# A change to a kernel

A Trainium2 kernel in Tile. Each change is traced through the code before it is run; then its result is given, and at the end why.

## The inputs

The reference program's inputs, by name, type and shape:

~~~text
x: float32 [32, 112, 256]
ctx_1024: float32 [32, 375, 256]
L0_attn_W_qkv: float32 [256, 768]
L0_attn_W_out: float32 [256, 256]
L0_xattn_Wq: float32 [256, 256]
L0_xattn_Wkv: float32 [256, 512]
L0_xattn_Wo: float32 [256, 256]
L0_xattn_rel_bias: float32 [32, 16]
L0_ffn_router_w: float32 [8, 256]
L0_ffn_gate_w: float32 [8, 256, 512]
L0_ffn_gate_b: float32 [8, 512]
L0_ffn_up_w: float32 [8, 256, 512]
L0_ffn_up_b: float32 [8, 512]
L0_ffn_down_w: float32 [8, 512, 256]
L0_ffn_down_b: float32 [8, 256]
~~~

## The kernel

This version passes the check below. Parts that the changes do not touch are left out, as marked.

~~~python
from contextlib import ExitStack
from functools import partial
import numpy as np
import concourse.bass as bass
import concourse.tile as tile
from concourse import mybir
from concourse.masks import make_identity
from concourse._compat import with_exitstack
F32 = mybir.dt.float32
I32 = mybir.dt.int32
AF = mybir.ActivationFunctionType
ALU = mybir.AluOpType
AX = mybir.AxisListType
PSUM = bass.MemoryType.PSUM
DRAM = bass.MemoryType.DRAM
B, S, D = 32, 112, 256
H, DH = 16, 16
K = 375
WINDOW = 64
NBUCKET = 32
E, FF = 8, 512
P = 128
GB = 4
NG = B // GB
GT = GB * S
KC = 125
NKC = K // KC
NC2 = D // P
NFC = FF // P
NREL = S + K - 1
MASKED = -1.0e30
FAR = 3.0e38
EPS = 1e-5
NX = 5
NWARM = 24
LAG = 4
CAP = B * S
EARLY = 6
NFIRST = 10
NPAIR = 14
NHALF = 15
NT = NPAIR + NHALF
NB = 2 * NPAIR + NHALF
TOK = B * S
ROW = D + 1 + E
NONE = E * CAP
IN_ORDER = {mybir.EngineType.PE, mybir.EngineType.DVE, mybir.EngineType.Activation}
FILLS = 28
WROW = NC2 * FF * 2 + NFC * D + 2 * NFC
def _bucket(rel):
    n = abs(rel)
    starts = (12, 16, 23, 32, 46, 64, 91)
    b = n if n < 8 else 8 + sum(n >= s for s in starts)
    return b + (16 if rel > 0 else 0)
def _one_hot_buckets():
    t = np.zeros((NBUCKET, NREL), np.float32)
    for j in range(NREL):
        t[_bucket(K - 1 - j), j] = 1.0
    return t
def _head_parity():
    odd = (np.arange(P) // DH) % 2
    return np.stack([1 - odd, odd], 1).astype(np.float32)
# ... lines 63 to 80 left out
):
    nc = tc.nc
    const = ctx.enter_context(tc.tile_pool(name="const", bufs=1))
    resid = ctx.enter_context(tc.tile_pool(name="resid", bufs=1))
    slots = ctx.enter_context(tc.tile_pool(name="slots", bufs=1, space=DRAM))
    xs = {}
    taken = resid.tile([P, E], F32, name="taken")
    xslots = slots.tile([NONE + 1, ROW], F32, name="xslots")
    def load_x(g):
        xs[g] = resid.tile([S, GB, D], F32, tag="x", name=f"x{g}", bufs=NX)
        nc.sync.dma_start(xs[g], x[g * GB:(g + 1) * GB].rearrange("b s d -> s b d"))
    load_x(0)
    ident = const.tile([P, P], F32, name="ident")
    make_identity(nc, ident)
    par = const.tile([P, 2], F32, name="par")
    nc.sync.dma_start(par, parity)
    loose = {}
    def pool_order():
        traced = nc.cur_bb.bb.instructions
        mark, before_these, these, group = traced[-1], [], [], None
        def queue():
# ... lines 102 to 106 left out
            for ins in traced[k:]:
# ... lines 108 to 113 left out
                for other in before_these:
                    tc.add_manual_dep(
# ... lines 116 to 122 left out
    keep = ctx.enter_context(tc.tile_pool(name="keep", bufs=1))
    small = ctx.enter_context(tc.tile_pool(name="small", bufs=3))
    dram = ctx.enter_context(tc.tile_pool(name="dram", bufs=1, space=DRAM))
    ps_sc = ctx.enter_context(tc.tile_pool(name="ps_sc", bufs=4, space=PSUM))
    ps_tr = ctx.enter_context(tc.tile_pool(name="ps_tr", bufs=2, space=PSUM))
    ps_pj = ctx.enter_context(tc.tile_pool(name="ps_pj", bufs=2, space=PSUM))
    def whole(name, shape, pattern, base=0, channel=0):
        i = keep.tile(shape, I32, tag="whole", name=f"{name}_i")
        nc.gpsimd.iota(i, pattern=pattern, base=base, channel_multiplier=channel)
        f = keep.tile(shape, F32, name=name)
        nc.gpsimd.tensor_copy(f, i)
        return f
    def over(v, shape, axis):
        return v.unsqueeze(axis).to_broadcast(shape)
    def row_of(ap):
        return bass.IndirectOffsetOnAxis(ap=ap, axis=0)
    with ExitStack() as att, ExitStack() as own_att:
        wpool = att.enter_context(tc.tile_pool(name="wpool", bufs=1))
        one = att.enter_context(tc.tile_pool(name="one", bufs=1))
        two = att.enter_context(tc.tile_pool(name="two", bufs=2))
        selfp = own_att.enter_context(tc.tile_pool(name="selfp", bufs=1, side="right"))
        def weight(name, ap, n, pool=wpool):
            t = pool.tile([P, NC2, n], F32, tag=name, name=name)
            nc.sync.dma_start(t, ap.rearrange("(c p) n -> p c n", p=P))
            return t
        w_qkv_sb = weight("w_qkv_sb", w_qkv, 3 * D, selfp)
        w_out_sb = weight("w_out_sb", w_out, D, selfp)
        hot = two.tile([NBUCKET, NREL], F32, tag="ct", name="hot")
        nc.sync.dma_start(hot, one_hot)
        rb = wpool.tile([NBUCKET, H], F32, name="rb")
# ... lines 153 to 156 left out
        rw_sb = keep.tile([P, NC2, 32], F32, name="rw_sb")
        db_sb = keep.tile([64, D], F32, name="db_sb")
        gates_sb = keep.tile([S, 2, 2, 32], F32, name="gates_sb")
# ... lines 160 to 166 left out
        neghalf = keep.tile([S, GB], F32, name="neghalf")
        nc.gpsimd.memset(neghalf, -0.5)
        normed = {}
        def first_norm():
            xg = xs[0]
            st = small.tile([S, GB, nc.vector.BN_STATS_DIM], F32, tag="st", name="st_first")
            mv = small.tile([S, GB, nc.vector.BN_AGGR_DIM], F32, tag="mv", name="mv_first")
            rstd = small.tile([S, GB], F32, tag="rstd", name="rstd_first")
            shift = small.tile([S, GB], F32, tag="shift", name="shift_first")
            xn = selfp.tile([S, GB, D], F32, tag="xn", name="xn_first")
            pairs = slice(0, 2), slice(2, 4)
            for two_ in pairs:
                for b in range(GB)[two_]:
                    nc.vector.bn_stats(out=st[:, b, :], in_=xg[:, b, :])
                    nc.vector.bn_aggr(out=mv[:, b, :], in_=st[:, b, :])
                nc.gpsimd.tensor_scalar(rstd[:, two_], mv[:, two_, 1], EPS, None, op0=ALU.add)
                nc.gpsimd.tensor_tensor(
                    rstd[:, two_], rstd[:, two_], neghalf[:, two_], op=ALU.pow
                )
            for two_ in pairs:
                nc.vector.scalar_tensor_tensor(
                    shift[:, two_], mv[:, two_, 0], -1.0, rstd[:, two_],
                    op0=ALU.mult, op1=ALU.mult,
                )
                even, odd = range(GB)[two_]
                nc.scalar.activation(
                    xn[:, even, :], xg[:, even, :], AF.Identity,
                    bias=shift[:, even:even + 1], scale=rstd[:, even:even + 1],
                )
                nc.vector.tensor_scalar(
                    xn[:, odd, :], xg[:, odd, :], rstd[:, odd:odd + 1], shift[:, odd:odd + 1],
                    op0=ALU.mult, op1=ALU.add,
                )
            normed[0, 1] = [xn]
        warm = ps_pj.tile([P, P], F32, tag="pj", name="warm")
        for _ in range(NWARM):
            nc.tensor.matmul(warm, ident, ident, start=True, stop=True)
        first_norm()
        wmask = selfp.tile([S, S], F32, name="wmask")
        nc.gpsimd.memset(wmask, 0.0)
        nc.gpsimd.affine_select(
            out=wmask, in_=wmask, compare_op=ALU.is_ge, fill=MASKED,
            base=0, pattern=[[-1, S]], channel_multiplier=1,
        )
        nc.gpsimd.affine_select(
            out=wmask, in_=wmask, compare_op=ALU.is_gt, fill=MASKED,
            base=WINDOW, pattern=[[1, S]], channel_multiplier=-1,
        )
        before = keep.tile([S, E, E], F32, name="before")
        nc.gpsimd.memset(before, 1.0)
        nc.gpsimd.affine_select(
            out=before, in_=before, compare_op=ALU.is_gt, fill=0.0,
            base=0, pattern=[[1, E], [-1, E]], channel_multiplier=0,
        )
        earlier = keep.tile([S, S], F32, name="earlier")
        nc.gpsimd.memset(earlier, 1.0)
        nc.gpsimd.affine_select(
            out=earlier, in_=earlier, compare_op=ALU.is_gt, fill=0.0,
            base=0, pattern=[[1, S]], channel_multiplier=-1,
        )
        ones = keep.tile([S, P], F32, name="ones")
# ... lines 228 to 230 left out
        zeros = wpool.tile([P, ROW], F32, name="zeros")
# ... lines 232 to 236 left out
        bias = wpool.tile([S, H, K], F32, name="bias")
        def spread_bias():
            vps = ps_pj.tile([P, 512], F32, tag="pj", name="vps")
            nc.tensor.matmul(vps[:H, :NREL], rb, hot, start=True, stop=True)
            by_rel = two.tile([H, NREL], F32, tag="ct", name="by_rel")
            nc.vector.tensor_copy(by_rel, vps[:H, :NREL])
            by_rel_d = dram.tile([H, NREL], F32, name="by_rel_d")
# ... lines 244 to 252 left out
        def follow(ins, others, reason):
            for other in others:
                tc.add_manual_dep(
                    ins, other.name,
                    mybir.DependencyInfo(mybir.DependencyClass.Sync, mybir.DependencyReason.DATA),
                    reason=reason,
                )
        def padded(name, rows, n, pool=wpool):
            t = pool.tile([rows, n, H, 2 * DH], F32, name=name)
            nc.gpsimd.memset(t, 0.0)
            nc.gpsimd.memset(t[:, :, :, DH:DH + 1], 1.0)
            return t
        v_self = padded("v_self", S, GB, selfp)
        outs = [one.tile([P, 2, 2, NC2, P], F32, name=f"outs{i}") for i in range(2)]
        for t in outs:
            nc.gpsimd.memset(t[:, :, :, :, S:], 1.0)
        v_cross = [padded(f"v_cross{i}", KC, NKC) for i in range(2)]
        self_in, cross_q, keys, turned, avs = {}, {}, {}, {}, {}
        def norm(g, n):
            xg = xs[g]
            st = small.tile([S, GB, nc.vector.BN_STATS_DIM], F32, tag="st", name=f"st{g}_{n}")
            mv = small.tile([S, GB, nc.vector.BN_AGGR_DIM], F32, tag="mv", name=f"mv{g}_{n}")
            rstd = small.tile([S, GB], F32, tag="rstd", name=f"rstd{g}_{n}")
            shift = small.tile([S, GB], F32, tag="shift", name=f"shift{g}_{n}")
            tag, width = ("xr", ROW) if n == 3 else ("xn", D)
            xn = (keep if n == 3 else selfp).tile([S, GB, width], F32, tag=tag, name=f"xn{g}_{n}")
            for b in range(GB):
                nc.vector.bn_stats(out=st[:, b, :], in_=xg[:, b, :])
                nc.vector.bn_aggr(out=mv[:, b, :], in_=st[:, b, :])
            nc.gpsimd.tensor_scalar(rstd, mv[:, :, 1], EPS, None, op0=ALU.add)
            nc.gpsimd.tensor_tensor(rstd, rstd, neghalf, op=ALU.pow)
            nc.gpsimd.tensor_tensor(shift, mv[:, :, 0], rstd, op=ALU.mult)
            nc.gpsimd.tensor_scalar(shift, shift, -1.0, None, op0=ALU.mult)
            normed[g, n] = xn, rstd, shift
        def scale(g, n, b2):
            xn, rstd, shift = normed[g, n][:3]
            for b in (2 * b2, 2 * b2 + 1):
                nc.scalar.activation(
                    xn[:, b, :D], xs[g][:, b, :], AF.Identity,
                    bias=shift[:, b:b + 1], scale=rstd[:, b:b + 1],
                )
            if b2 == 1:
                normed[g, n] = [xn]
        def norm_t(g, n, c):
            if c == 0:
                normed[g, n].append(keep.tile([P, NC2, GT], F32, tag="xnT", name=f"xnT{g}_{n}"))
            xn, xnT = normed[g, n]
            tp = ps_pj.tile([P, GB, S], F32, tag="pj", name=f"tp{g}_{n}_{c}")
            for b in range(GB):
                nc.tensor.transpose(tp[:, b, :], xn[:, b, c * P:(c + 1) * P], ident[:S, :S])
            nc.scalar.copy(xnT[:, c, :], tp.rearrange("p b s -> p (b s)"))
        def project(ps, w, xT):
            for k in range(NC2):
                nc.tensor.matmul(ps, w[:, k, :], xT[:, k, :], start=(k == 0), stop=(k == NC2 - 1))
        def by_parity(dst, ps):
            for p in range(2):
                nc.scalar.mul(dst[:, p, :], ps, par[:, p:p + 1])
        def self_q(g, c):
            q = selfp.tile([P, GT], F32, tag=f"q_self{c}", name=f"q_self{g}_{c}")
            ps = ps_pj.tile([P, GT], F32, tag="pj", name=f"qps{g}_{c}")
            project(ps, w_qkv_sb[:, :, c * P:(c + 1) * P], normed[g, 1][1])
            nc.scalar.mul(q, ps, DH ** -0.5)
            self_in[g, c] = [q]
        def self_k(g, c):
            k = selfp.tile([P, 2, GT], F32, tag=f"k_self{c}", name=f"k_self{g}_{c}")
            ps = ps_pj.tile([P, GT], F32, tag="pj", name=f"kps{g}_{c}")
            project(ps, w_qkv_sb[:, :, D + c * P:D + (c + 1) * P], normed[g, 1][1])
            by_parity(k, ps)
            self_in[g, c].append(k)
        def heads(v):
            return v.rearrange("q (h d) -> q h d", d=DH)
        def self_v(g, b2):
            xnT = normed[g, 1][1]
            ps = ps_pj.tile([S, 2, D], F32, tag="pj", name=f"vps{g}_{b2}")
            for i in range(2):
                b = 2 * b2 + i
                for k in range(NC2):
                    nc.tensor.matmul(
# ... lines 331 to 333 left out
            nc.scalar.copy(
                v_self[:, 2 * b2:2 * b2 + 2, :, 0:DH],
                ps.rearrange("q i (h d) -> q i h d", d=DH),
            )
        def cross_queries(g, c):
            if c == 0:
                cross_q[g] = two.tile([P, NC2, 2, GT], F32, tag="q_cross", name=f"q_cross{g}")
            ps = ps_pj.tile([P, GT], F32, tag="pj", name=f"q2ps{g}_{c}")
            project(ps, wq_sb[:, :, c * P:(c + 1) * P], normed[g, 2][1])
            by_parity(cross_q[g][:, c], ps)
        def load_context(g, b):
            ct = two.tile([P, NC2, K], F32, tag="ct", name=f"ct{g}_{b}")
            nc.sync.dma_start(ct, ctx_t[g * GB + b].rearrange("(c p) k -> p c k", p=P))
            keys[g, b] = [ct]
        def cross_k(g, b, c):
            if c == 0:
                keys[g, b].append(two.tile([P, NC2, K], F32, tag="kT", name=f"kT{g}_{b}"))
            ct, kT = keys[g, b]
            ps = ps_pj.tile([P, K], F32, tag="pj", name=f"k2ps{g}_{b}_{c}")
            project(ps, wkv_sb[:, :, c * P:(c + 1) * P], ct)
            nc.scalar.copy(kT[:, c, :], ps)
        def cross_v(g, b, js):
            ct = keys[g, b][0]
            ps = ps_pj.tile([KC, len(js), D], F32, tag="pj", name=f"v2ps{g}_{b}_{js[0]}")
# ... lines 358 to 367 left out
        def scores(cross, selfs):
            name = "_".join(str(v) for part in (cross or (), *selfs) for v in part)
            w = two.tile([S, 4, K + S], F32, tag="w", name=f"w{name}", bufs=3)
            low = small.tile([S, 3, 4], F32, tag="low", name=f"low{name}")
            at = K if cross else 0
            sc = [ps_sc.tile([S, 512], F32, tag="sc", name=f"sc{name}_{r}") for r in range(4)]
            if cross:
                g, b, s = cross
                c, p = divmod(s, 2)
                kT, q = keys[g, b][1], cross_q[g]
                for r in range(4):
                    rows = slice(32 * r, 32 * r + 32)
# ... lines 380 to 383 left out
            if selfs:
# ... lines 385 to 388 left out
                for r in range(4):
                    rows = slice(32 * r, 32 * r + 32)
                    nc.tensor.matmul(
                        sc[r][:, at:at + n * S].rearrange("q (p k) -> q p k", p=n),
                        q[rows, at_b], k[rows, p:p + n, at_b], start=True, stop=True,
                    )
            spans = []
            if cross:
                spans.append((0, K))
            spans += [(at + i * S, at + (i + 1) * S) for i in range(len(selfs))]
            for r in range(4):
                for i, (lo, hi) in enumerate(spans):
                    if cross and i == 0:
                        c, p = divmod(cross[2], 2)
                        add = bias[:, 8 * c + 2 * r + p, :]
                    else:
                        add = wmask
                    nc.vector.tensor_tensor_reduce(
                        out=w[:, r, lo:hi], in0=sc[r][:, lo:hi], in1=add,
                        scale=-1.0, scalar=FAR, op0=ALU.add, op1=ALU.min,
                        accum_out=low[:, i, r:r + 1],
                    )
            for i, (lo, hi) in enumerate(spans):
# ... lines 412 to 414 left out
                )
            return w
        def weigh(cross, selfs, j, w):
            n = NKC if cross else 0
            if j == 0:
                name = "_".join(str(v) for part in (cross or (), *selfs) for v in part)
                wT = two.tile([KC, NKC + 1, 4, S], F32, tag="wT", name=f"wT{name}", bufs=3)
                if cross:
                    turned["c", *cross] = wT, 0
                for i, part in enumerate(selfs):
                    turned["s", *part] = wT, n + i
            wT, _ = turned[("c", *cross) if cross else ("s", *selfs[0])]
            lo, m = (j * KC, KC) if j < n else (n * KC + (j - n) * S, S)
            kind = "c" if j < n else "s"
            tp = ps_tr.tile([KC, 4, S], F32, tag="tr", name=f"{kind}tr{wT.name}_{j}")
            for r in range(4):
                nc.tensor.transpose(tp[:m, r, :], w[:, r, lo:lo + m], ident[:S, :S])
            nc.scalar.activation(wT[:m, j], tp[:m], AF.Exp, scale=-1.0)
        def average(half, cross, own):
            sides = [("c", cross)] * bool(cross) + [("s", own)] * bool(own)
            av = ps_pj.tile(
# ... lines 436 to 458 left out
        def divide(cross, own):
            out_t, n = avs[cross, own], bool(cross) + bool(own)
            by_q = one.tile([P, 2, 2, 8, 2 * DH], F32, tag="by_q", name=f"by_q{len(queries)}")
# ... lines 462 to 466 left out
            tot = small.tile([P, 32], F32, tag="tot_av", name=f"tot_av{len(queries)}")
# ... lines 468 to 473 left out
        def turn(cross, own):
            out_t, by_q, n = avs[cross, own], queries[cross, own], bool(cross) + bool(own)
            for i in range(n):
                nc.vector.transpose(
                    out_t[:, i, 0].rearrange("q c k -> q (c k)"),
                    by_q[:, i, :, :, 0:DH].rearrange("q p m d -> q m p d"),
                )
        def attended(cross, own):
# ... lines 482 to 484 left out
            ps = ps_pj.tile([S, len(sides), D], F32, tag="pj", name=f"ops{name}")
# ... lines 486 to 496 left out
        def logits(g):
            xnT = normed[g, 3][1]
            ps = ps_pj.tile([P, S], F32, tag="pj", name=f"lgps{g}")
            for k in range(NC2):
                for b in range(GB):
                    nc.tensor.matmul(
                        ps[32 * b:32 * b + 32, :], rw_sb[:, k, :], xnT[:, k, b * S:(b + 1) * S],
                        start=(k == 0), stop=(k == NC2 - 1),
                    )
            lT = small.tile([P, S], F32, tag="lT", name=f"lT{g}", bufs=1)
            nc.scalar.copy(lT, ps)
            probs[g] = lT
        def choose(g):
            ps = ps_pj.tile([S, GB, 32], F32, tag="pj", name=f"lg{g}")
            nc.tensor.transpose(ps.rearrange("s b e -> s (b e)"), probs[g], ident)
            lg = ps[:, :, :E]
            top = small.tile([S, GB], F32, tag="top", name=f"top{g}")
            pr = small.tile([S, GB, E], F32, tag="pr", name=f"pr{g}")
            nc.vector.tensor_reduce(top, lg, AX.X, ALU.max)
            nc.vector.tensor_tensor(
                pr, lg, top.unsqueeze(2).to_broadcast([S, GB, E]), op=ALU.subtract
            )
            nc.scalar.activation(pr, pr, AF.Exp)
            probs[g] = [pr]
        def rank(g):
            pr = probs[g][0]
            tot = small.tile([S, GB], F32, tag="tot", name=f"tot{g}")
# ... lines 524 to 530 left out
            gt = small.tile(four, F32, tag="gt", name=f"gt{g}", bufs=1)
            eq = small.tile(four, F32, tag="eq", name=f"eq{g}", bufs=1)
# ... lines 533 to 535 left out
        def front(g):
            pr, gt, eq = probs[g]
            nc.gpsimd.tensor_tensor(
                eq, eq, before.unsqueeze(1).to_broadcast(four), op=ALU.mult
            )
            nc.gpsimd.tensor_tensor(gt, gt, eq, op=ALU.add)
        def gate(g):
            pr, gt, _ = probs.pop(g)
            rank = small.tile([S, GB, E], F32, tag="rank", name=f"rank{g}")
            nc.vector.tensor_reduce(rank, gt, AX.X, ALU.add)
            picks = small.tile([S, 2, GB, E], F32, tag="picks", name=f"picks{g}")
            nc.gpsimd.tensor_scalar(picks[:, 0], rank, 0.5, None, op0=ALU.is_lt)
            nc.gpsimd.tensor_scalar(picks[:, 1], rank, 1.5, None, op0=ALU.is_lt)
            nc.gpsimd.tensor_tensor(pr, pr, picks[:, 1], op=ALU.mult)
            picked[g] = picks
            gates_of[g] = pr
        def weight_gates(g):
            pr = gates_of[g]
            tot2 = small.tile([S, GB], F32, tag="tot", name=f"tot2{g}")
# ... lines 555 to 569 left out
        def count(g):
            count = ps_pj.tile([P, 2, GB * E], F32, tag="pj", name=f"count{g}")
# ... lines 572 to 574 left out
            row = small.tile([S, GB, E], F32, tag="row", name=f"row{g}")
# ... lines 576 to 582 left out
        def address(g):
            row, picks = rows_of[g], picked.pop(g)
            part = small.tile([S, 2, GB, E], F32, tag="part", name=f"part{g}")
            at = small.tile([S, 2, GB], F32, tag="at", name=f"at{g}")
            for k in range(2):
                nc.gpsimd.tensor_tensor(part[:, k], row, picks[:, k], op=ALU.mult)
            nc.gpsimd.tensor_tensor(part[:, 1], part[:, 1], part[:, 0], op=ALU.subtract)
            nc.vector.tensor_reduce(at, part, AX.X, ALU.add)
            to = small.tile([S, 2, GB], I32, tag="to", name=f"to{g}")
            nc.vector.tensor_copy(to, at)
            rows_of[g] = to
        def send(g, b):
            to, xn = rows_of[g], normed[g, 3][0]
            for k in range(2):
                sent = nc.gpsimd.indirect_dma_start(
                    out=xslots, out_offset=bass.IndirectOffsetOnAxis(
                        ap=to[:, k, b:b + 1], axis=0),
                    in_=xn[:, b, :], in_offset=None,
                )
                tc.declare_no_dep(sent.ins, group="sent", reason="rows differ")
                tc.add_to_no_dep_group("sent", sent.ins)
                all_sent.append(sent.ins)
                loose[sent.ins.name] = "sent"
        def blank(i, after):
            n = NONE // FILLS
            part = xslots[i * n:(i + 1) * n, :].rearrange("(p n) d -> p n d", p=P)
            filled = nc.sync.dma_start(part, zeros.unsqueeze(1).to_broadcast([P, n // P, ROW]))
            follow(filled.ins, [scored[after]], "not sooner")
        turned_gates = {}
        def turn_gates(g):
            tp = ps_pj.tile([64, 2, S], F32, tag="pj", name=f"gtp{g}")
            for i in range(2):
                nc.tensor.transpose(
                    tp[:, i, :], gates_sb[:, i].rearrange("s b e -> s (b e)"), ident[:S, :S]
                )
            gT = small.tile([64, 2, S], F32, tag="gT", name=f"gT{g}", bufs=1)
            nc.scalar.copy(gT, tp)
            turned_gates[g] = gT
        def down_bias(g):
            gT = turned_gates.pop(g)
            ps = [ps_pj.tile([S, 2, D], F32, tag="pj", name=f"dbps{g}_{b2}") for b2 in range(2)]
# ... lines 624 to 641 left out
        slot_at = keep.tile([P, NB], F32, name="slot_at")
        beyond = keep.tile([P, NB], F32, name="beyond")
        for at_blocks, n, m in ((pairs, NPAIR, 2), (singles, NHALF, 1)):
            for t, step, base in ((slot_at, m * P, 0), (beyond, 0, TOK)):
                i = keep.tile([P, n, m], I32, tag="whole", name=f"of{m}_{base}_i")
# ... lines 647 to 652 left out
        upto = keep.tile([P, E, E], F32, name="upto")
# ... lines 654 to 658 left out
        plans = {}
        def tmp(name, shape, tag=None, **kw):
            return keep.tile(shape, F32, tag=tag or name, name=f"{name}{len(plans)}", **kw)
        def marks(v, edges_, op, name):
            n = edges_.shape[-1]
            fills = tmp(f"fills_{name}", [P, E, n], "large")
            out_ = tmp(name, [P, E], bufs=2)
            nc.vector.tensor_tensor(fills, over(v, [P, E, n], 2), edges_, op=op)
            nc.vector.tensor_reduce(out_, fills, AX.X, ALU.add)
            return out_
        def lay_out(which, npair, nhalf, start, have, pairs_of, blocks_of):
# ... lines 670 to 675 left out
            def in_order(k, counts):
                sums = tmp("sums", [P, E, E])
                nc.vector.tensor_tensor(sums, over(counts, [P, E, E], 1), upto, op=ALU.mult)
                nc.vector.tensor_reduce(ends[:, k], sums, AX.X, ALU.add)
                nc.vector.tensor_tensor(begins[:, k], ends[:, k], counts, op=ALU.subtract)
# ... lines 681 to 687 left out
            if nhalf:
# ... lines 689 to 694 left out
                nc.vector.tensor_scalar(
                    behind[:, 1], behind[:, 1], float(P), None, op0=ALU.mult
                )
                yield
            own, past = tmp("own", [P, nt, E], bufs=2), tmp("past", [P, nt, E], "large")
            values = {"shift": tmp("shift_by", [P, 2, E]), "rest": tmp("rest_by", [P, 2, E])}
            for k, n, tiles_at, m in kinds:
                by = [P, n, E]
# ... lines 703 to 709 left out
                nc.vector.tensor_tensor(
                    values["shift"][:, k], start, behind[:, k], op=ALU.subtract
                )
                nc.vector.tensor_tensor(values["rest"][:, k], have, behind[:, k], op=ALU.add)
# ... lines 714 to 717 left out
            weigh_i = keep.tile([P, nt], I32, tag="weigh", name=f"weigh{which}", bufs=2)
            nc.vector.tensor_scalar(
                expert, expert, float(E - 1), float(P), op0=ALU.min, op1=ALU.mult
            )
            nc.vector.tensor_scalar(weigh_i, expert, lane[:, 0:1], None, op0=ALU.add)
            of_tile = {}
            for name in ("shift", "rest"):
                part = tmp(f"part_of_{name}", [P, nt, E], "large")
                for k, n, tiles_at, m in kinds:
                    nc.vector.tensor_tensor(
                        part[:, tiles_at], own[:, tiles_at],
                        over(values[name][:, k], [P, n, E], 1), op=ALU.mult,
                    )
                of_tile[name] = tmp(f"{name}_of", [P, nt])
# ... lines 732 to 734 left out
            there, rows = tmp("there", [P, nb]), tmp("rows", [P, nb])
            for out_, op, v in ((there, ALU.is_lt, "rest"), (rows, ALU.add, "shift")):
                for k, n, tiles_at, m in kinds:
                    at = slice(k * 2 * npair, k * 2 * npair + n * m)
                    of = slice(k * 2 * NPAIR, k * 2 * NPAIR + n * m)
                    nc.vector.tensor_tensor(
                        out_[:, at].rearrange("p (i h) -> p i h", h=m),
                        slot_at[:, of].rearrange("p (i h) -> p i h", h=m),
                        over(of_tile[v][:, tiles_at], [P, n, m], 2), op=op,
                    )
            nc.vector.scalar_tensor_tensor(
                rows, rows, float(-NONE), there, op0=ALU.add, op1=ALU.mult
            )
            rows_i = keep.tile([P, nb], I32, tag="rows_i", name=f"rows_i{which}", bufs=2)
            nc.vector.tensor_scalar(rows_i, rows, float(NONE), None, op0=ALU.add)
            aside = tmp("aside", [P, nb], bufs=2)
            nc.vector.tensor_scalar(aside, there, -1.0, 1.0, op0=ALU.mult, op1=ALU.add)
            for k, n, tiles_at, m in kinds:
                at = slice(k * 2 * npair, k * 2 * npair + n * m)
                of = slice(k * 2 * NPAIR, k * 2 * NPAIR + n * m)
                nc.vector.tensor_tensor(aside[:, at], aside[:, at], beyond[:, of], op=ALU.mult)
            plans[which] = weigh_i, rows_i, aside, own, paired
        def first_plan():
            have = tmp("have", [P, E], bufs=2)
            nc.vector.tensor_tensor(have, taken, region, op=ALU.subtract)
            full = marks(have, edges[:, :, 2::2], ALU.is_ge, "pairs_of")
            yield
            yield from lay_out(0, NFIRST, 0, region, have, full, None)
        def later_plan():
            done = plans[0][4]
            start, have = tmp("start", [P, E]), tmp("have", [P, E], bufs=2)
            nc.vector.scalar_tensor_tensor(
                start, done, float(2 * P), region, op0=ALU.mult, op1=ALU.add
            )
            nc.vector.tensor_tensor(have, taken, start, op=ALU.subtract)
            blocks_of = marks(have, edges, ALU.is_gt, "blocks_of")
            pairs_of = marks(blocks_of, evens, ALU.is_ge, "pairs_of")
            yield
            yield from lay_out(1, NPAIR, NHALF, start, have, pairs_of, blocks_of)
        order = [(0, i, 2 * i, 2) for i in range(NFIRST)]
        halves = 0
        for i in range(NPAIR):
            order.append((1, i, 2 * i, 2))
            while halves * NPAIR < (i + 1) * NHALF:
                order.append((1, NPAIR + halves, 2 * NPAIR + halves, 1))
                halves += 1
        pool_of, fetched = {}, {}
        def fetch(k):
            which, i, first, n = order[k]
            weigh_i, rows_i = plans[which][:2]
            early = k < 2
            w = pool_of["early" if early else "wts"].tile(
                [P, WROW], F32, tag="w", name=f"w{k}", bufs=2 if early else 5
            )
            nc.gpsimd.indirect_dma_start(
                out=w, out_offset=None, in_=expert_w, in_offset=row_of(weigh_i[:, i:i + 1])
            )
            xg = pool_of["early" if early else "work"].tile(
                [P, 2, ROW], F32, tag="xg", name=f"xg{k}", bufs=2 if early else 5
            )
            for h in range(n):
                got = nc.gpsimd.indirect_dma_start(
                    out=xg[:, h, :], out_offset=None, in_=xslots,
                    in_offset=row_of(rows_i[:, first + h:first + h + 1]),
                )
                follow(got.ins, all_sent[:2 * B * EARLY // NG] if which == 0 else all_sent, "rows")
            fetched[k] = w, xg
        def target(k):
            which, i, first, n = order[k]
            aside, own = plans[which][2:4]
            xg, work = fetched[k][1], pool_of["work"]
            to = work.tile([P, 2], I32, tag="to", name=f"to{k}")
            gates = work.tile([P, 2, E], F32, tag="gates", name=f"gates{k}")
            gate = work.tile([P, 2], F32, tag="gate", name=f"gate{k}")
            nc.vector.tensor_tensor(
                to[:, :n], xg[:, :n, D], aside[:, first:first + n], op=ALU.add
            )
            nc.vector.tensor_tensor(
                gates[:, :n], xg[:, :n, D + 1:], over(own[:, i], [P, n, E], 1), op=ALU.mult
            )
            nc.vector.tensor_reduce(gate[:, :n], gates[:, :n], AX.X, ALU.add)
            return to, gate
        def tiles_of(k):
            return pool_of["work" if k else "early"]
        def once(k, n=1):
            return {} if k else {"bufs": n}
        def hidden_of(k):
            return tiles_of(k).tile([P, NFC, 2 * P], F32, tag="hid", name=f"hid{k}", **once(k))
        def turned_in(k):
            n, xg = order[k][3], fetched[k][1]
            tp = ps_tr.tile([P, NC2, 2 * P], F32, tag="tr", name=f"xtp{k}")
            for c in range(NC2):
                for h in range(n):
                    nc.tensor.transpose(
                        tp[:, c, h * P:(h + 1) * P], xg[:, h, c * P:(c + 1) * P], ident
                    )
            xT = tiles_of(k).tile([P, NC2, 2 * P], F32, tag="xT", name=f"xT{k}", **once(k))
            nc.vector.tensor_copy(xT[:, :, :n * P], tp[:, :, :n * P])
            return xT
        def hidden(k, xT, hid, f):
            st, w = order[k][3] * P, fetched[k][0]
            bias_at = 2 * NC2 * FF + NFC * D
            ps = ps_sc.tile([P, 2, 2 * P], F32, tag="sc", name=f"gu{k}_{f}")
            for m in range(2):
                for c in range(NC2):
                    lo = (m * NC2 + c) * FF + f * P
                    nc.tensor.matmul(
                        ps[:, m, :st], w[:, lo:lo + P], xT[:, c, :st],
                        start=(c == 0), stop=(c == NC2 - 1),
                    )
            sil = tiles_of(k).tile([P, 2 * P], F32, tag="sil", name=f"sil{k}_{f}", **once(k, 2))
            nc.scalar.activation(
                sil[:, :st], ps[:, 0, :st], AF.Silu, bias=w[:, bias_at + f:bias_at + f + 1]
            )
            nc.vector.scalar_tensor_tensor(
                hid[:, f, :st], ps[:, 1, :st], w[:, bias_at + NFC + f:bias_at + NFC + f + 1],
                sil[:, :st], op0=ALU.add, op1=ALU.mult,
            )
        def down(k, hid, to, gate):
            n, w = order[k][3], fetched.pop(k)[0]
            py = ps_pj.tile([P, 2, D], F32, tag="pj", name=f"py{k}")
            for h in range(n):
# ... lines 857 to 862 left out
            y = pool_of["work"].tile([P, 2, D], F32, tag="y", name=f"y{k}")
            for h in range(n):
                nc.scalar.mul(y[:, h, :], py[:, h, :], gate[:, h:h + 1])
                added = nc.gpsimd.indirect_dma_start(
                    out=out, out_offset=row_of(to[:, h:h + 1]), in_=y[:, h, :], in_offset=None,
                    compute_op=ALU.add,
                )
# ... lines 870 to 874 left out
        def begin():
            begun.extend((turned_in(0), hidden_of(0)))
        def go_on(f):
            hidden(0, *begun, f)
        def experts():
            fetch(2)
            pending = None
            for k in range(len(order)):
                if k + 3 < len(order):
                    fetch(k + 3)
                if k:
                    hid = hidden_of(k)
                    for f in range(NFC):
                        hidden(k, xT, hid, f)
                        if f == 1:
                            yield
                else:
                    hid = begun[1]
                    yield
                to, gate = target(k)
                yield
                if k + 1 < len(order):
                    xT = turned_in(k + 1)
                if pending is not None:
                    down(*pending)
                pending = (k, hid, to, gate)
                if k == len(order) - 2:
                    down(*pending)
                    pending = None
            down(*pending)
        steps, averages, items = {}, {}, {}
        def put(slot, fn, *args):
            steps.setdefault(slot, []).append(partial(fn, *args))
        late = {}
        def put_late(slot, fn, *args):
            late.setdefault(slot, []).append(partial(fn, *args))
        def put_norm(norm_at, norm_t_at, g, n):
            put_late(norm_at - 1, norm, g, n)
            for c in range(NC2):
                put(norm_at + 1, scale, g, n, c)
            for c in range(NC2):
                put(norm_t_at, norm_t, g, n, c)
        def put_self_inputs(g, norm_at, norm_t_at, at, v_at):
            put_norm(norm_at, norm_t_at, g, 1)
            for c in range(NC2):
                put(at[c], self_q, g, c)
                put(at[c], self_k, g, c)
                put(v_at[c], self_v, g, c)
        def put_queries(g, norm_at, norm_t_at, q_at):
            put_norm(norm_at, norm_t_at, g, 2)
            for c in range(NC2):
                put(q_at + c, cross_queries, g, c)
        def put_route(g, norm_at, norm_t_at):
            put_norm(norm_at, norm_t_at, g, 3)
            put(norm_t_at + 1, logits, g)
            for i, fn in enumerate((choose, rank, front, gate, weight_gates, count, address)):
                put_late(norm_t_at + 1 + i, fn, g)
            for b in range(GB):
                put(norm_t_at + 8 + b, send, g, b)
            put(norm_t_at + 7, turn_gates, g)
            put_late(norm_t_at + 9, down_bias, g)
        lead = 20
        slot_of = {}
        def place(slot, kind, *parts):
            cross, selfs = items.get(slot, (None, []))
            if kind == "c":
                cross = parts[0]
            else:
                selfs = list(parts)
            items[slot] = cross, selfs
            for part in parts:
                slot_of[kind, *part] = slot
        base = {g: lead + g * 4 * GB for g in range(NG + 1)}
        for b in range(GB):
            for c in range(NC2):
                for g, first in ((0, 0), (1, 9)):
                    place(first + 2 * b + c, "s", (g, b, 2 * c), (g, b, 2 * c + 1))
            for s in range(4):
                for g in range(NG):
                    place(base[g] + 4 * b + s, "c", (g, b, s))
                for g in range(2, NG):
                    place(base[g - 2] + LAG + 4 * b + s, "s", (g, b, s))
        for half in range(2):
            for kind in "cs":
                for g in range(NG):
                    for b in range(GB):
                        slot = slot_of[kind, g, b, 2 * half + 1] + 3
                        averages.setdefault((slot, half), {})[kind] = g, b
        for (slot, half), sides in averages.items():
            if half == 1:
                both = sides.get("c"), sides.get("s")
                put_late(slot, divide, *both)
                put_late(slot + 1, turn, *both)
                put_late(slot + 2, attended, *both)
        for i in range(FILLS):
            after = divmod(i // 4, GB) + (i % 4,)
            put(slot_of["c", *after], blank, i, after)
        batches = [(g, b) for g in range(NG) for b in range(GB)]
        for i, gb in enumerate(batches):
            prior = [slot_of["c", *batches[i - 1], s] for s in range(4)] if i else [15, 16, 17, 18]
            put(slot_of["c", *batches[i - 2], 1] if i > 1 else 0, load_context, *gb)
            put(prior[1], cross_k, *gb, 0)
            put(prior[2], cross_k, *gb, 1)
            put(prior[3], cross_v, *gb, (0, 1))
            put(slot_of["c", *gb, 0], cross_v, *gb, (2,))
        for c in range(NC2):
            put(-2, norm_t, 0, 1, c)
            for fn in (self_q, self_k):
                put(c - 1, fn, 0, c)
            put(c, self_v, 0, c)
        put(-1, spread_bias)
        put_self_inputs(1, 0, 5, (7, 8), (10, 11))
        put_queries(0, 14, 17, 18)
        for g in range(NG):
            if g:
                put_route(g - 1, base[g] + 6, base[g] + 9)
            if g + 1 < NG:
                put_queries(g + 1, base[g] + 10, base[g] + 13, base[g] + 14)
            if g + 2 < NG:
                put_self_inputs(
                    g + 2, base[g] - 2, base[g] + 1, (base[g] + 2, base[g] + LAG),
                    (base[g] + 6, base[g] + 7),
                )
            if g >= NX:
                put(base[g - NX + 1] + 22, load_x, g)
        put_route(NG - 1, base[NG] + 5, base[NG] + 8)
        free_self, free_all = base[NG - 1], base[NG] + 5
        plan_at = {base[EARLY + 1] + 4: first_plan, base[NG] + 14: later_plan}
        for k in range(2):
            put(base[EARLY + 1] + 12 + k, fetch, k)
        put(base[NG] + 1, begin)
        put(base[NG] + 2, go_on, 0)
        steps[base[NG] + 3].insert(0, partial(go_on, 1))
        put(base[NG] + 3, go_on, 2)
        put_late(base[NG] + 4, go_on, 3)
        made = {}
        with tc.manual_schedule(engines=IN_ORDER):
            queue_pool = pool_order()
            def do(part):
                part()
                queue_pool()
            planning, tiles = iter(()), iter(())
            for slot in range(min(steps), max(steps) + 1):
                if slot == free_self:
                    own_att.close()
                    pool_of["early"] = ctx.enter_context(
                        tc.tile_pool(name="early", side="right", reuse_waits="tile")
                    )
                if slot == free_all:
                    att.close()
                    for name, bufs in (("wts", 5), ("work", 3)):
                        pool_of[name] = ctx.enter_context(
                            tc.tile_pool(name=name, bufs=bufs, reuse_waits="tile")
                        )
                    tiles = experts()
                if slot in plan_at:
                    planning = plan_at[slot]()
                if slot in items:
                    made[slot] = scores(*items[slot])
# ... lines 1034 to 1052 left out
                for fn in late.get(slot, []):
                    do(fn)
                next(planning, None)
                next(tiles, None)
                queue_pool()
            for _ in planning:
                next(tiles, None)
                queue_pool()
            for _ in tiles:
                queue_pool()
            queue_pool()
def kernel(**inputs):
# ... lines 1065 to 1067 left out
    def rows(w):
        n = w.shape[-1]
        return w.reshape(E, -1, P, n).transpose(0, 2, 1, 3).reshape(E * P, -1)
    expert_w = np.concatenate([
        rows(a["L0_ffn_gate_w"]), rows(a["L0_ffn_up_w"]), rows(a["L0_ffn_down_w"]),
        rows(a["L0_ffn_gate_b"][..., None]), rows(a["L0_ffn_up_b"][..., None]),
    ], 1)
    feeds = [
# ... lines 1076 to 1091 left out
    for name, v in feeds:
        v = np.ascontiguousarray(v)
        arrays[f"in_{name}_dram"] = v
        args.append(
            nc.dram_tensor(
# ... lines 1097 to 1099 left out
    args.append(nc.dram_tensor("out_0_dram", (TOK + 2 * P, D), F32, kind="ExternalOutput").ap())
# ... lines 1101 to 1105 left out
~~~

## The check

Each version is built for the chip and then run in the instruction-level simulator with its race detector on. The run must end, and the outputs must be finite and agree with the reference within bounds. A version can fail by a data race, a semaphore race, a deadlock, NaN or inf, wrong values, a read of memory that it has not written, or a refusal by the build. The simulator fills memory that was never written with NaN and refuses most reads of bytes that still belong to an earlier tile. Tile gives a tile its slot at its first write; tiles of one tag take their slots in the order in which the code first writes them, while other ready work may be reordered; a deadlock over slots is found when the kernel is built. The race detector takes semaphore waits and drains, with what follows from them, as order. Queue order serves between TensorE's matmuls and transposes, except in the row-tile case below; on another engine it does not order a compute instruction's write after an earlier compute instruction's read, whatever the distance. It also counts as data races, when nothing orders them, two engines on one PSUM bank and 32-partition quadrant, reads included; two matmuls from different row tiles of one tiling mode into one bank and quadrant; and two Pool instructions in which different Q7 cores both read or both write the same 16 partitions, the cores being counted from each operand's start partition. A wait on an engine's compute instruction covers its earlier compute instructions. Most reads of SBUF or PSUM bytes last written under another tensor's name are refused, padding included.

## Change 1, to the kernel above

~~~diff
--- before.py
+++ after.py
@@ -268,24 +268,33 @@
             nc.gpsimd.memset(t[:, :, :, :, S:], 1.0)
         v_cross = [padded(f"v_cross{i}", KC, NKC) for i in range(2)]
         self_in, cross_q, keys, turned, avs = {}, {}, {}, {}, {}
-        def norm(g, n):
+        def norm(g, n, b2):
             xg = xs[g]
-            st = small.tile([S, GB, nc.vector.BN_STATS_DIM], F32, tag="st", name=f"st{g}_{n}")
-            mv = small.tile([S, GB, nc.vector.BN_AGGR_DIM], F32, tag="mv", name=f"mv{g}_{n}")
+            if b2 == 0:
+                normed[g, n] = (
+                    small.tile([S, GB, nc.vector.BN_STATS_DIM], F32, tag="st", name=f"st{g}_{n}"),
+                    small.tile([S, GB, nc.vector.BN_AGGR_DIM], F32, tag="mv", name=f"mv{g}_{n}"),
+                )
+            st, mv = normed[g, n]
+            for b in (2 * b2, 2 * b2 + 1):
+                nc.vector.bn_stats(out=st[:, b, :], in_=xg[:, b, :])
+                nc.vector.bn_aggr(out=mv[:, b, :], in_=st[:, b, :])
+            if b2 == 0:
+                return
             rstd = small.tile([S, GB], F32, tag="rstd", name=f"rstd{g}_{n}")
             shift = small.tile([S, GB], F32, tag="shift", name=f"shift{g}_{n}")
-            tag, width = ("xr", ROW) if n == 3 else ("xn", D)
-            xn = (keep if n == 3 else selfp).tile([S, GB, width], F32, tag=tag, name=f"xn{g}_{n}")
-            for b in range(GB):
-                nc.vector.bn_stats(out=st[:, b, :], in_=xg[:, b, :])
-                nc.vector.bn_aggr(out=mv[:, b, :], in_=st[:, b, :])
             nc.gpsimd.tensor_scalar(rstd, mv[:, :, 1], EPS, None, op0=ALU.add)
             nc.gpsimd.tensor_tensor(rstd, rstd, neghalf, op=ALU.pow)
             nc.gpsimd.tensor_tensor(shift, mv[:, :, 0], rstd, op=ALU.mult)
             nc.gpsimd.tensor_scalar(shift, shift, -1.0, None, op0=ALU.mult)
-            normed[g, n] = xn, rstd, shift
+            normed[g, n] = rstd, shift
         def scale(g, n, b2):
-            xn, rstd, shift = normed[g, n][:3]
+            if b2 == 0:
+                tag, width = ("xr", ROW) if n == 3 else ("xn", D)
+                pool = keep if n == 3 else selfp
+                xn = pool.tile([S, GB, width], F32, tag=tag, name=f"xn{g}_{n}")
+                normed[g, n] = xn, *normed[g, n]
+            xn, rstd, shift = normed[g, n]
             for b in (2 * b2, 2 * b2 + 1):
                 nc.scalar.activation(
                     xn[:, b, :D], xs[g][:, b, :], AF.Identity,
@@ -304,9 +313,12 @@
         def project(ps, w, xT):
             for k in range(NC2):
                 nc.tensor.matmul(ps, w[:, k, :], xT[:, k, :], start=(k == 0), stop=(k == NC2 - 1))
-        def by_parity(dst, ps):
-            for p in range(2):
-                nc.scalar.mul(dst[:, p, :], ps, par[:, p:p + 1])
+        def by_parity(dst, ps, at_once=False):
+            nc.scalar.mul(dst[:, 0, :], ps, par[:, 0:1])
+            if at_once:
+                nc.vector.tensor_scalar(dst[:, 1, :], ps, par[:, 1:2], None, op0=ALU.mult)
+            else:
+                nc.scalar.mul(dst[:, 1, :], ps, par[:, 1:2])
         def self_q(g, c):
             q = selfp.tile([P, GT], F32, tag=f"q_self{c}", name=f"q_self{g}_{c}")
             ps = ps_pj.tile([P, GT], F32, tag="pj", name=f"qps{g}_{c}")
@@ -317,7 +329,7 @@
             k = selfp.tile([P, 2, GT], F32, tag=f"k_self{c}", name=f"k_self{g}_{c}")
             ps = ps_pj.tile([P, GT], F32, tag="pj", name=f"kps{g}_{c}")
             project(ps, w_qkv_sb[:, :, D + c * P:D + (c + 1) * P], normed[g, 1][1])
-            by_parity(k, ps)
+            by_parity(k, ps, g == 0)
             self_in[g, c].append(k)
         def heads(v):
             return v.rearrange("q (h d) -> q h d", d=DH)
@@ -340,7 +352,7 @@
                 cross_q[g] = two.tile([P, NC2, 2, GT], F32, tag="q_cross", name=f"q_cross{g}")
             ps = ps_pj.tile([P, GT], F32, tag="pj", name=f"q2ps{g}_{c}")
             project(ps, wq_sb[:, :, c * P:(c + 1) * P], normed[g, 2][1])
-            by_parity(cross_q[g][:, c], ps)
+            by_parity(cross_q[g][:, c], ps, g == 0)
         def load_context(g, b):
             ct = two.tile([P, NC2, K], F32, tag="ct", name=f"ct{g}_{b}")
             nc.sync.dma_start(ct, ctx_t[g * GB + b].rearrange("(c p) k -> p c k", p=P))
@@ -779,9 +791,9 @@
                 order.append((1, NPAIR + halves, 2 * NPAIR + halves, 1))
                 halves += 1
         pool_of, fetched = {}, {}
-        def fetch(k):
+        def fetch_weights(k):
             which, i, first, n = order[k]
-            weigh_i, rows_i = plans[which][:2]
+            weigh_i = plans[which][0]
             early = k < 2
             w = pool_of["early" if early else "wts"].tile(
                 [P, WROW], F32, tag="w", name=f"w{k}", bufs=2 if early else 5
@@ -789,6 +801,11 @@
             nc.gpsimd.indirect_dma_start(
                 out=w, out_offset=None, in_=expert_w, in_offset=row_of(weigh_i[:, i:i + 1])
             )
+            fetched[k] = [w]
+        def fetch_rows(k):
+            which, i, first, n = order[k]
+            rows_i = plans[which][1]
+            early = k < 2
             xg = pool_of["early" if early else "work"].tile(
                 [P, 2, ROW], F32, tag="xg", name=f"xg{k}", bufs=2 if early else 5
             )
@@ -798,7 +815,10 @@
                     in_offset=row_of(rows_i[:, first + h:first + h + 1]),
                 )
                 follow(got.ins, all_sent[:2 * B * EARLY // NG] if which == 0 else all_sent, "rows")
-            fetched[k] = w, xg
+            fetched[k].append(xg)
+        def fetch(k):
+            fetch_weights(k)
+            fetch_rows(k)
         def target(k):
             which, i, first, n = order[k]
             aside, own = plans[which][2:4]
@@ -909,7 +929,8 @@
         def put_late(slot, fn, *args):
             late.setdefault(slot, []).append(partial(fn, *args))
         def put_norm(norm_at, norm_t_at, g, n):
-            put_late(norm_at - 1, norm, g, n)
+            for c in range(NC2):
+                put_late(norm_at - 2 + c, norm, g, n, c)
             for c in range(NC2):
                 put(norm_at + 1, scale, g, n, c)
             for c in range(NC2):
@@ -932,7 +953,7 @@
             for b in range(GB):
                 put(norm_t_at + 8 + b, send, g, b)
             put(norm_t_at + 7, turn_gates, g)
-            put_late(norm_t_at + 9, down_bias, g)
+            put(norm_t_at + 9, down_bias, g)
         lead = 20
         slot_of = {}
         def place(slot, kind, *parts):
@@ -981,10 +1002,11 @@
             put(-2, norm_t, 0, 1, c)
             for fn in (self_q, self_k):
                 put(c - 1, fn, 0, c)
+        for c in range(NC2):
             put(c, self_v, 0, c)
         put(-1, spread_bias)
         put_self_inputs(1, 0, 5, (7, 8), (10, 11))
-        put_queries(0, 14, 17, 18)
+        put_queries(0, 13, 17, 18)
         for g in range(NG):
             if g:
                 put_route(g - 1, base[g] + 6, base[g] + 9)
@@ -992,16 +1014,17 @@
                 put_queries(g + 1, base[g] + 10, base[g] + 13, base[g] + 14)
             if g + 2 < NG:
                 put_self_inputs(
-                    g + 2, base[g] - 2, base[g] + 1, (base[g] + 2, base[g] + LAG),
+                    g + 2, base[g] - 2 if g else 9, base[g] + 1, (base[g] + 2, base[g] + LAG),
                     (base[g] + 6, base[g] + 7),
                 )
             if g >= NX:
                 put(base[g - NX + 1] + 22, load_x, g)
         put_route(NG - 1, base[NG] + 5, base[NG] + 8)
         free_self, free_all = base[NG - 1], base[NG] + 5
-        plan_at = {base[EARLY + 1] + 4: first_plan, base[NG] + 14: later_plan}
+        plan_at = {base[EARLY + 1] - 1: first_plan, base[NG] + 14: later_plan}
         for k in range(2):
-            put(base[EARLY + 1] + 12 + k, fetch, k)
+            put(base[EARLY + 1] + 5 + 2 * k, fetch_weights, k)
+            put(base[EARLY + 1] + 6 + 2 * k, fetch_rows, k)
         put(base[NG] + 1, begin)
         put(base[NG] + 2, go_on, 0)
         steps[base[NG] + 3].insert(0, partial(go_on, 1))
~~~

### Trace

1. The diff, hunk by hunk.
 - `norm` is split by `b2`. The `st` and `mv` tiles (tags `st`, `mv`, `small`, bufs 3) are parked in `normed`. The `xn` tile() call moves to `scale`.
 - `by_parity` gains `at_once`, a VectorE write of `dst[:, 1, :]` from the PSUM tile `ps`. It is used by `self_k` and `cross_queries` for g == 0.
 - `fetch` splits into `fetch_weights` (tag `w`) and `fetch_rows` (tag `xg`).
 - `put_norm` puts the halves in the late lists of norm_at-2 and norm_at-1. `down_bias` moves from late to the ordinary steps.
 - `self_v` for group 0 is put after all q/k parts.
 - `put_queries(0, ...)` has norm_at 13 instead of 14. `put_self_inputs` for group 2 has norm_at 9 instead of 18.
 - `first_plan` starts at base[7]-1. Fetches move to base[7]+5..+8.

2. Does the state in `normed` unpack correctly? `norm(.., 0)` stores (st, mv). `norm(.., 1)` reads it and stores (rstd, shift). `scale(.., 0)` stores (xn, rstd, shift), and `scale(.., 1)` unpacks three and leaves [xn]. `norm_t` at c == 0 appends xnT. The shapes agree. For group 1, norm_at 0 gives late slots -2 and -1. `put(-2, norm_t, 0, 1, c)` makes min(steps) = -2, so both are run.

3. Do the early halves read x before attention has added to it? Group 0 self items sit at slots 2b+c, so s=3 of b is at 2b+1 and `attended` is late at 2b+1+3+2 = 2b+6, which is 6, 8, 10, 12. `norm(0,2,0)` is late at 11 and reads b 0 and 1. `norm(0,2,1)` is late at 12 and reads b 3, whose `attended` is in the same late list but was appended earlier, by the `averages` loop. For n=3, b 3 is attended at base[g+1]+4, and the half that reads b 2 and 3 is at +5. These orders hold, as far as the printed part of `attended` shows.

4. Is the new VectorE operand legal? `ps` is one fp32 PSUM tensor input, `par[:, 1:2]` is a [P,1] scalar in SBUF, and the output is fp32 SBUF. The Trainium skill's PSUM page limits VectorE to one PSUM tensor input, which is kept. ScalarE and VectorE both read one bank, which that page calls a collision if simultaneous. Tile serialises same-bank accesses of two engines within a tensor, so this pair gets a wait.

5. Which tiles share tag `xn`? `selfp` is opened with bufs=1 and `pool.tile([S, GB, width], F32, tag=tag, ...)` passes no bufs, so n=1 and n=2 of every group, and `xn_first`, use one slot. Each tile but `xn_first` holds it from the first ACTIVATE in `scale` to the last transpose in `norm_t`. Running the schedule:
 - xn_first: written before the slots, transposed at -2.
 - xn1_1: norm_at 0, scaled at 1, transposed at 5.
 - xn2_1: norm_at 9, scaled at 10; norm_t_at is still `base[g] + 1` = 21, so transposed at 21.
 - xn0_2: norm_at 13, scaled at 14, transposed at 17.

6. Do the lifetimes of xn2_1 and xn0_2 overlap? Under the old numbers xn0_2 was scaled at 15 and transposed at 17, and xn2_1 was scaled at 19 and transposed at 21, so they were disjoint. Now xn2_1 takes the slot at 10 and keeps it until the PE reads at 21. xn0_2 needs the same slot at 14.

7. Can another order rescue it? The body runs under `tc.manual_schedule(engines=IN_ORDER)`, with PE, DVE and Activation listed.
 - ScalarE: the ACTIVATE writing xn0_2 (slot 14) waits for the release of xn2_1, hence for `nc.tensor.transpose(tp[:, b, :], xn[:, b, ...])` of `norm_t(2, 1, c)`.
 - PE: those transposes (slot 21) stand behind the transposes of `norm_t(0, 2, c)` (slot 17), which read xn0_2.
 - Those reads wait for the slot-14 ACTIVATE.
 The ring is closed: Act at 14, PE at 21, PE at 17, Act at 14. First writes of one tag follow code order, so xn0_2 cannot take the slot before xn2_1, whose first write is at 10. No second slot exists.

8. Could the release come sooner, for example through a copy of xn2_1 before slot 14? The only reader of `normed[2, 1][0]` in the printed lines is `norm_t`, put at norm_t_at for both c. Nothing ends the lifetime before 21.

9. Does the same happen for other groups? For g=1, group 3 is scaled at 36-2+1 = 35 and transposed at 37. Queries of group 1 are scaled at 31 and transposed at 33. Queries of group 2 are scaled at 47 and transposed at 49. These are disjoint, so only g == 0 took the constant 9. n == 3 uses tag `xr` in `keep` and does not join.

10. The remaining places. `count(5)` is late at base[6]+15 = base[7]-1, and `next(planning)` comes after the late list, so `taken` includes group 5. Sends of group 5 end at base[7]+4, so `all_sent[:48]` is complete when `fetch_rows` runs at +6. The plan has six `next` calls (base[7]-1 to +4) before `fetch_weights` at +5. Whether that suffices depends on yields in left-out lines of `lay_out`, so it stays open. `down_bias` at norm_t+9 still follows `turn_gates` at +7.

11. Weighing: the cycle over the single `xn` slot is certain on every order that respects the in-order engines, and it lies at slots 10 to 21, well before the open question of the plan. The forecast is that the build finds a deadlock over slots.

Verdict before the run: it deadlocks (chance of passing: 3 in 100).

### Result

The version deadlocked.

~~~text
DeadlockException: Deadlock detected!
Tile x5_4402 (needed by I-4403, InstDMACopy from kernel.py::91) is waiting for a slot of tag 'x' of pool 'resid' (bufs=5); all of that tag's slots are held by x0_65, x1_126, x2_128, x3_130, x4_132.
Tile ct0_2_1286 (needed by I-1287, InstDMACopy from kernel.py::358) is waiting for a slot of tag 'ct' of pool 'two' (bufs=2); all of that tag's slots are held by ct0_0_341, ct0_1_343.
Tile xn0_2_1028 (needed by I-1029, InstActivation from kernel.py::299) is waiting for a slot of tag 'xn' of pool 'selfp' (bufs=1); all of that tag's slots are held by xn2_1_820.
If the tiles on a line above must be live at the same time, raise bufs= for their tag or give some of them another tag.
  line 1124, in kernel: with tile.TileContext(nc) as tc:
~~~

## Trying a fix

Steps 5 to 7 found this fault. The message's xn0_2_1028, wanted by Activation I-1029, waits for the one slot of tag 'xn' in selfp (bufs=1), held by xn2_1_820. The repair scales xn2_1 after slot 17 while its statistics stay early.

~~~diff
--- before.py
+++ after.py
@@ -933,5 +933,5 @@
                 put_late(norm_at - 2 + c, norm, g, n, c)
             for c in range(NC2):
-                put(norm_at + 1, scale, g, n, c)
+                put(max(norm_at + 1, norm_t_at - 3), scale, g, n, c)
             for c in range(NC2):
                 put(norm_t_at, norm_t, g, n, c)
~~~

xn2_1 is now scaled at slot 18, behind the slot-17 transposes of xn0_2, and leaves at 21. xn0_2 keeps slot 14 and xn1_1 moves from 1 to 2; all later groups keep their slots. rstd2_1 and shift2_1 live from late 8 to 18, with only group 0's pair first written between, inside bufs=3. No space is added. The remaining risk is a fault in the moved plan, the fetches or down_bias that the deadlock hid; a pass is likely. Chance of passing: 86 in 100.

The patched version passed the check.

The pass confirms that xn2_1, scaled at slot 18 behind xn0_2's transposes at 17, closes no ring; the patched version was not run on a chip. The patch cures the fault. It gives up the early scale of xn2_1 and delays xn1_1's from 1 to 2, which the fault did not need. The early statistics, at late slots 7 and 8, and xn0_2's slot 14 stay.

## Why change 1 failed

With one slot for a tag, a tile's last read must be able to finish before the next tile's first write. That a tile gets its slot at its first write comes from the check's text; that it keeps it until its last reader agrees with the message's list of holders. The in-order queues come from `manual_schedule(engines=IN_ORDER)`. Before change 1, `base[g] - 2` put the scale of xn2_1 at slot 19, after xn0_2's transposes.

On a chip. The build stops while the instructions are being ordered, so no program exists and nothing reaches a chip.

The trace in hindsight. The forecast was right, and steps 5 to 7 decided it. One detail of step 3 does not hold for the last group: `put_route(NG - 1, base[NG] + 5, base[NG] + 8)` puts the half that reads b 2 and 3 late at base[NG]+4, not +5. That is the same late list as the `attended` of b 3, which the `averages` loop appended earlier, so the order still holds. Step 10 left the number of yields in `lay_out` open; the patched version keeps that plan timing and passed, so they suffice. Step 10's `taken` rests on left-out lines of `count`, and step 3 partly on those of `attended`.

To carry over. When a change moves a stage in a hand-ordered schedule, list for each tag with few slots the first write and last read of every tile. Where a tile's first write finds all the slots of its tag held, check that the release it waits for does not itself depend, through an in-order engine's queue or a data dependency, on work that waits for that tile.
